# A change to a kernel

A Trainium2 kernel in raw Bass. Each change is traced through the code before it is run; then its result is given, and at the end why.

## The inputs

The reference program's inputs, by name, type and shape:

~~~text
L0_attn_x: float32 [1, 1024, 256]
L0_attn_Wq: float32 [16, 256, 16]
L0_attn_bq: float32 [16, 16]
L0_attn_Wk: float32 [16, 256, 16]
L0_attn_bk: float32 [16, 16]
L0_attn_Wv: float32 [16, 256, 16]
L0_attn_bv: float32 [16, 16]
L0_attn_Wo: float32 [256, 256]
L0_attn_bo: float32 [256]
L0_ffn_router_w: float32 [32, 256]
L0_ffn_router_b: float32 [32]
L0_ffn_gate_w: float32 [32, 192, 256]
L0_ffn_up_w: float32 [32, 192, 256]
L0_ffn_down_w: float32 [32, 256, 192]
L0_ffn_shared_gate_w: float32 [192, 256]
L0_ffn_shared_up_w: float32 [192, 256]
L0_ffn_shared_down_w: float32 [256, 192]
L1_attn_wq: float32 [256, 256]
L1_attn_wk: float32 [256, 256]
L1_attn_wv: float32 [256, 256]
L1_attn_wo: float32 [256, 256]
L1_ffn_w_norm: float32 [256]
L1_ffn_w_router: float32 [256, 32]
L1_ffn_w_gate: float32 [32, 256, 176]
L1_ffn_w_up: float32 [32, 256, 176]
L1_ffn_w_down: float32 [32, 176, 256]
L1_ffn_sw_gate: float32 [256, 704]
L1_ffn_sw_up: float32 [256, 704]
L1_ffn_sw_down: float32 [704, 256]
L1_ffn_w_shared_gate: float32 [256, 1]
~~~

## The kernel

This version passes the check below. Parts that the changes do not touch are left out, as marked.

~~~python
import numpy as np
import concourse.bass as bass
from concourse import mybir
from contextlib import ExitStack
F32 = mybir.dt.float32
BF16 = mybir.dt.bfloat16
I32 = mybir.dt.int32
U32 = mybir.dt.uint32
ALU = mybir.AluOpType
ACT = mybir.ActivationFunctionType
AX = mybir.AxisListType
P = 128
T = 1024
NT = T // P
D = 256
KD = D // P
H = 16
DH = D // H
HG = 4
NG = H // HG
CH = 512
NC = T // CH
TPC = CH // P
E = 32
K = 4
SCALE = DH ** -0.5
LN_EPS = 1e-5
RMS_EPS = 1e-6
BIG = 1.0e30
SKIP = float(1 << 20)
CAP = 128
PARTS = 3
Q_PARTS = (0, 0, 0, 1, 1, 1, 2)
K_PARTS = (0, 1, 2, 0, 1, 2, 0)
COPY_ORDER = (((0, 0), (0, 1), (1, 0), (0, 2), (1, 1), (1, 2)), ((0, 0), (1, 0), (0, 1), (1, 1), (0, 2), (1, 2)))
LIST_AFTER = (3, 7)
HM = H // KD
NPROD = 7
KQ = NPROD * DH
NSH = 2
KX = KQ + NSH
GP = HG * DH
INTER = (192, 176)
SHARED = (192, 704)
HALF = P // 2
FULL = 1
SFULL = tuple(w // P for w in SHARED)
UPC = 2 * FULL + 1
EW = KD * UPC * P + D
SHARED_AT = (0, NC * (SFULL[0] + 1))
TILES = (64, 32)
E0 = (0, TILES[0])
NR = (E, E + 1)
RING = 4
ROW_RING = 8
OUT_RING = 4
SPARE = 16
QUARTERS = 4
QT = NT // QUARTERS
R0 = (0, TILES[0] // ROW_RING)
W0 = (0, TILES[0] // RING)
SLOTS_AT = D
GATES_AT = D + K
W = D + 2 * K
def exp_steps():
    out = [(0, b) for b in range(TPC)]
    for b in range(TPC):
        out += [(1, b), (1, TPC + b)]
    return out
STEPS = exp_steps()
NSTEP = len(STEPS)
def max_units():
    units = []
    for i in range(NT):
        if i >= TPC:
            units += [(0, i, hh, 1, 0, CH) for hh in range(HG)]
        w = (i % TPC + 1) * P
        n = {1: 4, 2: 2, 3: 1, 4: 1}[w // P]
        units += [(1, i, hh, n, (i // TPC) * CH, w) for hh in range(0, HG, n)]
    return units
MAX_UNITS = max_units()
NMAX = len(MAX_UNITS)
CHUNK_UNITS = [sum(u[1] < TPC * (c + 1) for u in MAX_UNITS) for c in range(NC)]
RB = 3
PB = 3
OWN_RATE, NEXT_RATE = 5, (5, 4, 4, 4)
OWN_AHEAD, NEXT_AHEAD = 6, 10
LATE_K = {4: (6, 0), 7: (6, 1), 10: (7, 0), 13: (7, 1)}
ROWS_AT = (6, NSTEP - 2)
# ... lines 90 to 94 left out
    for st in range(last + 2):
# ... lines 96 to 125 left out
SCHEDULE = schedule()
UNITS = [x for x in SCHEDULE if x[0] in ("max", "rows", "turn")]
UNIT_NO = {x: n for n, x in enumerate(UNITS)}
EMPTIED = [sum(y[0] != "rows" for y in UNITS[:n + 1]) for n in range(len(UNITS))]
ROWS_DONE = [sum(y[0] == "rows" for y in UNITS[:n + 1]) for n in range(len(UNITS))]
DIAGONAL = [b >= TPC * c for c, b in STEPS]
def masked_steps(st):
    g, s = divmod(st, NSTEP)
    return g * sum(DIAGONAL) + sum(DIAGONAL[:s + 1])
NORMS = (("attention0a", TPC), ("attention0b", TPC), ("output0", NT), ("experts0", TPC), ("sum0", NT),
         ("attention1", TPC), ("output1", NT), ("experts1", NT), ("sum1", NT))
SCALED = {name: n + 1 for n, (name, _) in enumerate(NORMS)}
NORMED = {name: sum(t for _, t in NORMS[:n]) for n, (name, _) in enumerate(NORMS)}
DVE_PARTS = ((0, 0), (0, 1))
POOL_PARTS = ((1, 0), (1, 1))
TURNS = tuple(f"{x}{L}" for L in range(2) for x in ("a", "y", "f"))
def turned(tag):
    return KD * TURNS.index(tag)
class Chain:
    def __init__(self, eng, sem):
        self.eng, self.sem, self.n = eng, sem, 0
    def step(self, ins):
        self.n += 1
        ins.then_inc(self.sem, 1)
    def wait(self, back=0):
        self.eng.wait_ge(self.sem, self.n - back)
    def link(self, ins):
        self.step(ins)
        self.wait()
def build(nc, a, out):
    ctx = ExitStack()
    with ctx:
        sems = {}
        def S(name):
            if name not in sems:
                sems[name] = ctx.enter_context(nc.semaphore(name))
            return sems[name]
        def left(L, m, j, part):
            who, those = ("pool", POOL_PARTS) if (m, j) in POOL_PARTS else ("dve", DVE_PARTS)
            return S(f"left{part}_{who}"), len(those) * L + those.index((m, j)) + 1
        def max_rows(eng, L, g, c):
            for j in range(NSH):
                eng.dma_start(QA[KQ + j:KQ + j + 1, HG * g:HG * (g + 1), c * CH:(c + 1) * CH],
                              mT[HG * j:HG * (j + 1), c * CH:(c + 1) * CH]).then_inc(S(f"max_rows{L}_{c}"), 16)
        def take_part(eng, L, m, j, part):
            eng.wait_ge(S(f"parts_p{part}_{L}"), 2 * m + j + 1)
            q = qkf(m, j)
            eng.tensor_tensor(q if part == 1 else by_rows(part_of(m, j, 2)), q, by_rows(part_of(m, j, part - 1)),
                              ALU.subtract)\
               .then_inc(left(L, m, j, part)[0], 1)
        def sb(name, shape, dt=F32):
            return ctx.enter_context(nc.sbuf_tensor(name, shape, dt))
        token_rows = [nc.dram_tensor(f"token_rows{L}", (T, W), F32).ap() for L in range(2)]
        outs = [nc.dram_tensor(f"outs{L}", (K * T + SPARE * TILES[0], D), F32).ap() for L in range(2)]
        xres = sb("xres", [P, NT, D])
        xn = sb("xn", [P, NT, W])
        xT = sb("xT", [P, KD, T])
        hb = sb("hb", [P, NT, D])
        identf = sb("identf", [P, P])
        identb = sb("identb", [P, P], BF16)
        mask_q = sb("mask_q", [P, P], BF16)
        before = sb("before", [P, P], BF16)
        ones = sb("ones", [P, P], BF16)
        stats = sb("stats", [P, NT, 6])
        mv = sb("mv", [P, NT, 2])
# ... lines 191 to 200 left out
        bias_o2 = sb("bias_o2", [1, 2, D])
        cos_t = sb("cos_t", [P, T])
        sin_t = sb("sin_t", [P, T])
        V = sb("V", [P, NT, H, 32])
# ... lines 205 to 209 left out
        QA = sb("QA", [P, H, T], BF16)
        KA = sb("KA", [P, H, T], BF16)
        X = sb("X", [P, 10240])
        def by_rows(t):
            return t.rearrange("p (c n) -> p c n", n=D)
        qk_first = w_sgu[:, :, :].rearrange("p k n -> p (k n)")[:, 0:2 * T].rearrange("p (j c n) -> p j c n", j=2, n=D)
        parts_first = X[:, 7168:10240].bitcast(BF16).rearrange("p (j r t) -> p j r t", j=2, r=PARTS)
        parts_k = sb("parts_k", [P, PARTS, T], BF16)
        parts_q = w_sdn[:, :, :].rearrange("p c n -> p (c n)").bitcast(BF16).rearrange("p (r t) -> p r t", r=PARTS)
        def qkf(m, j):
            return xn[:, TPC * j:TPC * (j + 1), 0:D] if m else qk_first[:, j, :, :]
        def part_of(m, j, part):
            return (parts_first[:, j, part, :], (parts_q, parts_k)[j][:, part, :])[m]
        probs = X[:, 0:PB * 2048].rearrange("p (n h t) -> p n h t", n=PB, h=HG)
        pv_sb = X[:, PB * 2048:PB * 2048 + 1024].rearrange("p (n t) -> p n t", n=2)
        y = hb
        swapped = X[:, 0:2 * T].rearrange("p (a t) -> p a t", a=2)
        by_cos = X[:, 2 * T:4 * T].rearrange("p (a t) -> p a t", a=2)
        rden = sb("rden", [P, 2, TPC, HG])
        mx = sb("mx", [P, 2, NT, HG])
        nb = sb("nb", [P, NT, NSH, HG], BF16)
        mT = sb("mT", [NSH * HG, T], BF16)
        acts = QA[:, :, :].rearrange("p h t -> p (h t)").bitcast(F32)
        KAf = KA[:, :, :].rearrange("p h t -> p (h t)").bitcast(F32)
        erows = X[:, 0:OUT_RING * D].rearrange("p (r n) -> p r n", r=OUT_RING)
        rowsT = X[:, 1088:1600].rearrange("p (r k n) -> p r k n", r=2, k=KD)
        eact = X[:, 1600:2112].rearrange("p (r n) -> p r n", r=2)
        esilu = X[:, 2112:2624].rearrange("p (r n) -> p r n", r=2)
        ssilu = X[:, 3072:4096].rearrange("p (r n) -> p r n", r=2)
        shout = X[:, 4096:6144].rearrange("p (t n) -> p t n", t=NT)
        Vall = V[:, :, :, :].rearrange("p a b c -> p (a b c)")
        sums = [t.rearrange("p (t n) -> p t n", t=NT) for t in
                (X[:, 6144:8192], X[:, 8192:10240], Vall[:, 0:2048], Vall[:, 2048:4096])]
        onehot = X[:, 8192:9216].rearrange("p (t k e) -> p t k e", t=NT, k=K)
# ... lines 244 to 249 left out
        def token_parts(L):
            return Vf[:, 2048:2048 + NT * K * TILES[L]].bitcast(BF16)\
                .rearrange("p (t k a n) -> p t k a n", t=NT, k=K, a=2)
        in_tile = X[:, 9216:10240].bitcast(BF16).rearrange("p (t k n) -> p t k n", t=NT, k=K)
# ... lines 254 to 266 left out
        iota_t = sb("iota_t", [P, TILES[0]])
        iota_p = sb("iota_p", [P, P], BF16)
        after_end = sb("after_end", [E, TILES[0]], BF16)
        upto = sb("upto", [E, 2, E], BF16)
        upto_n = sb("upto_n", [E, 2 * E], BF16)
        lev = sb("lev", [P, NT])
        lg = sb("lg", [P, NT, E + 1])
        top = sb("top", [P, NT, 8])
        tix = sb("tix", [P, NT, 8], U32)
        tixf = sb("tixf", [P, NT, K])
        picked = sb("picked", [P, NT, E], BF16)
        gate = sb("gate", [P, NT, K])
        gall = sb("gall", [P, NT, E])
        gsum = sb("gsum", [P, NT])
        sgate = sb("sgate", [P, NT])
        cnt = sb("cnt", [E, 1])
        levels = sb("levels", [E, NT])
        ntile = sb("ntile", [E, 1])
        tbeg = sb("tbeg", [P, E])
        tend = sb("tend", [E, 1])
        dest = sb("dest", [P, NT, E])
        slot = sb("slot", [P, NT, K])
        slot_i = X[:, 2944:2944 + NT * K].bitcast(I32).rearrange("p (t k) -> p t k", t=NT)
        place_i = X[:, 2752:2752 + NT * K].bitcast(I32).rearrange("p (t k) -> p t k", t=NT)
        tile_i = X[:, 2784:2784 + NT * K].bitcast(I32).rearrange("p (t k) -> p t k", t=NT)
        place = X[:, 2816:2816 + NT * K // 2].bitcast(BF16).rearrange("p (t k) -> p t k", t=NT)
        tile_no = X[:, 2848:2848 + NT * K].rearrange("p (t k) -> p t k", t=NT)
        texp_i = sb("texp_i", [1, TILES[0]], I32)
        ps = ctx.enter_context(nc.psum_tensor("ps", [P, 8, CH], F32))
        block = ctx.enter_context(nc.Block())
        @block.sync
        def _(sp):
# ... lines 299 to 302 left out
            def attention_weights(L):
                sp.dma_start(w_qkv[:, :, :, :], a[f"qkv{L}"].rearrange("a (k p) n -> p a k n", p=P))\
                  .then_inc(S(f"w_qkv{L}"), 16)
            def output_weights(L):
                sp.dma_start(w_o[:, :, :], a[f"wo{L}"].rearrange("(k p) n -> p k n", p=P)).then_inc(S(f"w_o{L}"), 16)
            def row_of(dst, name, sem):
                n = dst.shape[1]
                sp.dma_start(dst[:, :], a[name].rearrange("(o n) -> o n", o=1).broadcast_to([P, n])).then_inc(sem, 16)
            def expert_constants(L):
                n, f = (2 * SFULL[L] + 1) * P, SFULL[L]
                sp.dma_start(w_rt[:, :, 0:NR[L]], a[f"router{L}"].rearrange("(k p) n -> p k n", p=P))\
                  .then_inc(S(f"w_router{L}"), 16)
                sp.dma_start(w_sgu[:, :, 0:n], a[f"sgu{L}"]).then_inc(S(f"w_shared{L}"), 16)
                sp.dma_start(w_sdn[:, 0:f, :], a[f"sdn{L}"][0:f * P, :].rearrange("(c p) n -> p c n", p=P))\
                  .then_inc(S(f"w_shared{L}"), 16)
                sp.dma_start(w_sdn[0:SHARED[L] - f * P, f, :], a[f"sdn{L}"][f * P:SHARED[L], :])\
                  .then_inc(S(f"w_shared{L}"), 16)
            def zero_outs():
                for k in range(K):
                    sp.dma_start(outs[1][k * T:(k + 1) * T, :].rearrange("(t p) d -> p t d", p=P),
                                 empty[:, 0:D].rearrange("p (o d) -> p o d", o=1).broadcast_to([P, NT, D]))\
                      .then_inc(S("outs_zero"), 16)
            attention_weights(0)
            sp.dma_start(bias_qkv[:, :, :], a["bqkv"]).then_inc(S("bias_qkv"), 16)
            for L in range(2):
# ... lines 328 to 332 left out
                for x in range(NSH):
                    sp.dma_start(KA[KQ + x:KQ + x + 1, :, :], ones[:, :]).then_inc(S(f"k_ones{L}"), 16)
                for m in range(KD):
                    for e in range(2):
# ... lines 337 to 348 left out
                for g in range(NG):
                    for c in range(NC if g else 0):
                        sp.wait_ge(S(f"maxT{L}"), NC * g + c + 1)
                        max_rows(sp, L, g, c)
                        if g == 1 and c == 0:
                            output_weights(L)
                            if L == 0:
# ... lines 356 to 358 left out
                                row_of(w_nm, "w_norm", S("bias_o"))
                                sp.dma_start(cos_t[:, :], a["cos"]).then_inc(S("rope"), 16)
                                sp.dma_start(sin_t[:, :], a["sin"]).then_inc(S("rope"), 16)
                                sp.wait_ge(S("empty"), 1)
# ... lines 363 to 368 left out
                def weights_in(r, e):
                    sp.dma_start(w_ex[:, r, :], a[f"ex{L}"][bass.ds(e, 1)].rearrange("o p n -> (o p) n"))\
                      .then_inc(S(f"w_ex_{r}"), 16)
                    sp.dma_start(w_rest[0:HALF, r, :], a[f"dn{L}"][bass.ds(e, 1)].rearrange("o p n -> (o p) n"))\
                      .then_inc(S(f"w_rest_{r}"), 16)
                def expert_of(i):
                    return i if L == 1 else sp.value_load(texp_i[0:1, bass.ds(i, 1)], min_val=0, max_val=E - 1)
                def rows_out():
                    by_token = token_rows[L].rearrange("(t p) n -> p t n", p=P)
                    if L == 0:
                        sp.wait_ge(S("normed"), NORMED["experts0"] + TPC)
                        sp.wait_ge(S("normed_dve"), TPC)
                    else:
                        sp.wait_ge(S("xn_f1"), NT)
                    sp.dma_start(by_token[:, :, 0:D], xn[:, :, 0:D]).then_inc(S("rows_out"), 16)
                    sp.wait_ge(S(f"slot_no{L}"), 1)
                    sp.dma_start(by_token[:, :, D:W], xn[:, :, D:W]).then_inc(S("rows_out"), 16)
# ... lines 386 to 411 left out
        def _(pool):
# ... lines 413 to 418 left out
            for t in (identf, identb, mask_q):
                ch.step(pool.memset(t[:, :], 0.0))
            for t in (before, ones, ones_row):
                ch.step(pool.memset(t[:, :], 1.0))
            ch.step(pool.memset(upto[:, :, :], 1.0))
# ... lines 424 to 444 left out
                ch.step(pool.affine_select(out=upto[:, x, :], in_=upto[:, x, :], compare_op=ALU.is_ge, fill=0.0,
                                           base=x - 1, pattern=[[1, E]], channel_multiplier=-1))
            ch.wait()
            pool.memset(empty[:, 0:1], 0.0).then_inc(S("consts"), 1)
            pool.wait_ge(S("consts"), 1)
            for L in range(2):
                if L == 1:
                    pool.wait_ge(S("e_down"), TILES[0])
                if L == 0:
                    ch.link(pool.memset(V[:, :, :, DH + 1:], 0.0))
                    pool.memset(V[:, :, :, DH:DH + 1], 1.0).then_inc(S("v_pad"), 1)
                else:
                    pool.wait_ge(*left(1, 0, 1, 2))
                    for j in range(2):
                        pool.wait_ge(S("qk_sb1"), (2 + j + 1) * NC)
                        ch.step(pool.tensor_tensor(by_rows(by_cos[:, j, :]), qkf(1, j), by_rows(cos_t[:, :]), ALU.mult))
                        pool.wait_ge(S("swapped"), j + 1)
                        ch.link(pool.tensor_tensor(by_rows(swapped[:, j, :]), by_rows(swapped[:, j, :]),
                                                   by_rows(sin_t[:, :]), ALU.mult))
                        pool.tensor_tensor(qkf(1, j), by_rows(by_cos[:, j, :]), by_rows(swapped[:, j, :]), ALU.add)\
                            .then_inc(S("roped"), 1)
                for j in range(2):
                    take_part(pool, L, 1, j, 1)
                for st in range(NG * NSTEP):
                    c, b = STEPS[st % NSTEP]
                    if not DIAGONAL[st % NSTEP]:
                        continue
                    if st in (1, 2):
                        take_part(pool, L, 1, st - 1, 2)
                    off = b * P - c * CH
                    block_p = probs[:, st % PB, :, off:off + P]
                    pool.wait_ge(S(f"exp{L}"), 2 * st + 2)
                    pool.affine_select(out=block_p, in_=block_p, compare_op=ALU.is_ge, fill=0.0, base=0,
                                       pattern=[[0, HG], [1, P]], channel_multiplier=-1).then_inc(S(f"masked{L}"), 1)
                pool.wait_ge(S(f"attn_proj{L}"), NT)
                ch.link(pool.memset(rows, 0.0))
                f = SFULL[L]
                pool.memset(acts[HALF:P, f * T:(f + 1) * T], 0.0).then_inc(S("zero_rest"), 1)
                pool.memset(w_sdn[HALF:P, f, :], 0.0).then_inc(S("zero_rest"), 1)
                pool.memset(eact[HALF:P, :, P:2 * P], 0.0).then_inc(S("zero_rest"), 1)
                pool.memset(w_rest[HALF:P, :, :], 0.0).then_inc(S("zero_rest"), 1)
                def rows_in(i):
                    r = i % ROW_RING
                    if i >= ROW_RING:
                        pool.wait_ge(S("e_tr"), E0[L] + i - ROW_RING + 1)
                        pool.wait_ge(S("e_pick"), E0[L] + i - ROW_RING + 1)
                    pool.indirect_dma_start(
                        out=rows[:, r, :], out_offset=None, in_=token_rows[L],
                        in_offset=bass.IndirectOffsetOnAxis(ap=row_of_slot[L][:, i:i + 1], axis=0),
                        bounds_check=T - 1, oob_is_err=False).then_inc(S(f"rows_{r}"), 16)
                def rows_to_outs(i):
                    pool.wait_ge(S("e_sb"), E0[L] + i + 1)
                    pool.indirect_dma_start(
                        out=outs[L], out_offset=bass.IndirectOffsetOnAxis(ap=token[L][:, i:i + 1], axis=0),
                        in_=erows[:, i % OUT_RING, :], in_offset=None,
                        bounds_check=K * T + SPARE * TILES[0] - 1, oob_is_err=False).then_inc(S(f"written_{i % OUT_RING}"), 16)
# ... lines 501 to 511 left out
        def _(pe):
            pe.wait_ge(S("consts"), 1)
            def turn_out(tag, n):
                return S("xT_act" if n == 0 else "xT_dve"), turned(tag) + KD
            def transposes(tag, src, ready):
                for n in range(NC):
                    pe.wait_ge(*ready[n])
                    for k in range(KD):
                        for i in range(TPC):
                            mm = pe.transpose(ps[:, KD * n + k, i * P:(i + 1) * P],
                                              src[:, TPC * n + i, k * P:(k + 1) * P], identf[:, :])
                        mm.then_inc(S("turned"), 1)
            for L in range(2):
# ... lines 525 to 528 left out
                def qk_product(u, k):
                    m, j, n = u // 4, u // 2 % 2, u % 2
                    if k == 0 and m == 0:
                        pe.wait_ge(*turn_out(f"a{L}", n))
                    elif k == 0:
                        pe.wait_ge(S(f"v_sb{L}"), 2 * (u - 4) + 2)
                    mm = pe.matmul(ps[:, 4 + u % 4, :], w_qkv[:, j, k, m * P:(m + 1) * P],
                                   xT[:, k, n * CH:(n + 1) * CH], start=(k == 0), stop=(k == KD - 1))
                    if k == KD - 1:
                        mm.then_inc(S(f"qk_ps{L}"), 1)
                def qk_unit(u):
                    for k in range(KD):
                        qk_product(u, k)
# ... lines 542 to 552 left out
                def unit(x):
# ... lines 554 to 583 left out
                    mm.then_inc(S(f"unit{L}"), 1)
                def scores(st, p):
                    g, s = divmod(st, NSTEP)
                    c, b = STEPS[s]
# ... lines 588 to 590 left out
                    if st >= 1:
                        pe.wait_ge(S(f"exp{L}"), 2 * st + p - 1)
                    for x in range(2):
                        h = HG * g + 2 * p + x
                        mm = pe.matmul(ps[:, 4 + 2 * p + x, off:CH], KA[0:KX, h, b * P:(b + 1) * P],
                                       QA[0:KX, h, c * CH + off:(c + 1) * CH], start=True, stop=True)
                    mm.then_inc(S(f"sc{L}"), 1)
                def weigh(st):
                    g, s = divmod(st, NSTEP)
                    c, b = STEPS[s]
                    off = max(0, b * P - c * CH)
                    n = NC * g + c
                    pe.wait_ge(S(f"exp{L}"), 2 * st + 2)
                    if DIAGONAL[s]:
                        pe.wait_ge(S(f"masked{L}"), masked_steps(st))
                    if b == 0 and n >= 1:
                        pe.wait_ge(S(f"pv_sb{L}"), n)
# ... lines 608 to 611 left out
                def seed_output(bank):
                    pe.matmul(ps[:, bank, :], ones_row[:, :], bias_o2[:, :, :], start=True, stop=False)
# ... lines 614 to 664 left out
                def shared_up(u):
                    n, j = divmod(u, nsc)
                    if u >= 2:
                        pe.wait_ge(S(f"s_act{L}"), u - 1)
                    for x in range(2 if j < SFULL[L] else 1):
                        col = (x * SFULL[L] + j if j < SFULL[L] else 2 * SFULL[L]) * P
                        for k in range(KD):
                            mm = pe.matmul(ps[:, 2 * (u % 2) + x, :], w_sgu[:, k, col:col + P],
                                           xT[:, k, n * CH:(n + 1) * CH], start=(k == 0), stop=(k == KD - 1))
                    mm.then_inc(S("s_gu"), 1)
# ... lines 675 to 696 left out
                def list_tokens():
                    wide = 2 * TILES[L]
                    parts = token_parts(L)
                    for q in range(QUARTERS):
                        pe.wait_ge(S("token_hi"), NT * L + QT * (q + 1))
                        pe.wait_ge(S("listed"), 2 * QUARTERS * L + 2 * (q + 1))
                        for i in range(QT * q, QT * (q + 1)):
                            for k in range(K):
                                mm = pe.matmul(ps[:, 5, 2 * P:2 * P + wide], at_place[:, i, k, :],
                                               parts[:, i, k, :, :].rearrange("p a n -> p (a n)"),
                                               start=(i == 0 and k == 0), stop=(i == NT - 1 and k == K - 1))
                    mm.then_inc(S("token_ps"), 1)
# ... lines 709 to 714 left out
                def shared_down(i):
                    pe.wait_ge(S(f"s_act{L}"), nsc * (i // TPC + 1))
                    if i >= 2:
                        pe.wait_ge(S("sh_sb"), NT * L + i - 1)
                    for j in range(nsc):
                        mm = pe.matmul(ps[:, 6 + i % 2, 0:D], actv[:, j, i * P:(i + 1) * P], w_sdn[:, j, :],
                                       start=(j == 0), stop=(j == nsc - 1))
                    mm.then_inc(S("sh_down"), 1)
                for i in range(NT if L == 0 else TPC):
                    shared_down(i)
                def e_transpose(blk, r, first):
                    i = blk * ROW_RING + r
                    pe.wait_ge(S(f"rows_{r}"), 16 * (R0[L] + blk + 1))
                    if not (first and r < 2):
                        pe.wait_ge(S("rowsT"), E0[L] + i - 1)
                    for k in range(KD):
                        mm = pe.transpose(ps[:, r % 2, k * P:(k + 1) * P], rows[:, r, k * P:(k + 1) * P], identf[:, :])
                    mm.then_inc(S("e_tr"), 1)
# ... lines 733 to 745 left out
                def e_down(blk, r, first):
                    i = blk * ROW_RING + r
                    w = r % RING
                    pe.wait_ge(S("e_act"), 2 * (E0[L] + i) + 2)
                    pe.wait_ge(S(f"w_rest_{w}"), 16 * (W0[L] + blk * (ROW_RING // RING) + r // RING + 1))
                    if not (first and r < 2):
                        pe.wait_ge(S("e_sb"), E0[L] + i - 1)
                    pe.matmul(ps[:, 4 + r % 2, 0:D], eact[:, r % 2, 0:P], w_ex[:, w, KD * UPC * P:EW],
                              start=True, stop=False)
                    mm = pe.matmul(ps[:, 4 + r % 2, 0:D], eact[:, r % 2, P:2 * P], w_rest[:, w, :],
                                   start=False, stop=True)
                    mm.then_inc(S("e_down"), 1)
                def e_block(blk, first, last):
                    for r in range(ROW_RING):
                        if not (last and r == ROW_RING - 1):
                            e_transpose(blk + (r + 1) // ROW_RING, (r + 1) % ROW_RING, first and r + 1 < ROW_RING)
                        e_up(blk, r, first)
                        if not (first and r == 0):
                            e_down(blk + (-1 if r == 0 else 0), (r - 1) % ROW_RING, first)
# ... lines 765 to 776 left out
        def _(act):
            for L in range(2):
                def xT_copy(tag):
                    for k in range(KD):
                        act.wait_ge(S("turned"), NC * turned(tag) + k + 1)
                        if tag == "y0":
                            ins = nc.scalar.activation(xT[:, k, 0:CH], ps[:, k, :], ACT.Identity,
                                                       bias=bias_qkv[:, 2, k:k + 1])
                        else:
                            ins = nc.scalar.activation(xT[:, k, 0:CH], ps[:, k, :], ACT.Copy)
                        ins.then_inc(S("xT_act"), 1)
                def norm(i, dst, src):
                    nc.scalar.activation(dst, src, ACT.Identity, bias=shift[:, i:i + 1], scale=rstd[:, i:i + 1])\
                      .then_inc(S("normed"), 1)
                if L == 1:
                    act.wait_ge(S("summed0"), NC)
                    nc.scalar.activation(V[:, :, :, DH + 1:].rearrange("p t h d -> p (t h) d"),
                                         empty[:, 0:1].rearrange("p (a b) -> p a b", a=1)
                                         .broadcast_to([P, NT * H, 32 - DH - 1]), ACT.Copy).then_inc(S("v_pad"), 1)
                    nc.scalar.activation(V[:, :, :, DH:DH + 1].rearrange("p t h d -> p (t h d)"), ones[:, 0:NT * H], ACT.Copy)\
                      .then_inc(S("v_pad"), 1)
                for n in range(NC if L == 0 else 1):
                    act.wait_ge(S("scaled"), SCALED["attention0a"] + n if L == 0 else SCALED["attention1"])
                    for i in range(TPC * n, TPC * (n + 1)):
                        norm(i, xn[:, i, 0:D], xres[:, i, :])
                xT_copy(f"a{L}")
                if L == 0:
                    act.wait_ge(S("bias_qkv"), 16)
                def qk_out(u):
                    m, j, n = u // 4, u // 2 % 2, u % 2
                    act.wait_ge(S(f"qk_ps{L}"), u + 1)
                    dst = qkf(m, j)[:, 2 * n:2 * n + 2, :]
                    src = by_rows(ps[:, 4 + u % 4, :])
                    if L == 0:
                        ins = nc.scalar.activation(dst, src, ACT.Identity, bias=bias_qkv[:, j, m:m + 1])
                    else:
                        ins = nc.scalar.activation(dst, src, ACT.Copy)
                    ins.then_inc(S(f"qk_sb{L}"), 1)
                def split(m, j, part):
                    n = 2 * m + j
                    if part == 0 and L == 0:
                        act.wait_ge(S(f"qk_sb{L}"), (n + 1) * NC)
                    if part == 0 and L == 1:
                        act.wait_ge(S("roped"), n + 1)
                    if part == 1:
                        act.wait_ge(*left(L, m, j, 1))
                    nc.scalar.activation(by_rows(part_of(m, j, part)), qkf(m, j), ACT.Copy)\
                      .then_inc(S(f"parts_p{part + 1}_{L}"), 1)
                def v_out(q):
                    act.wait_ge(S(f"v_ps{L}"), 2 * q + 2)
                    for i in (2 * q, 2 * q + 1):
                        nc.scalar.activation(V[:, i, :, 0:DH],
                                             ps[:, 4 + q, i % 2 * D:(i % 2 + 1) * D].rearrange("p (h d) -> p h d", h=H),
                                             ACT.Copy).then_inc(S(f"v_sb{L}"), 1)
                if L == 0:
                    qk_out(0)
                    qk_out(1)
                    split(0, 0, 0)
                    qk_out(2)
                    split(0, 0, 1)
                    qk_out(3)
                    split(0, 1, 0)
                    split(0, 1, 1)
                    for q in range(4):
                        v_out(q)
                    qk_out(4)
                    qk_out(5)
                    split(1, 0, 0)
                    qk_out(6)
                else:
                    for u in range(4):
                        qk_out(u)
                    split(0, 0, 0)
                    v_out(0)
                    v_out(1)
                    split(0, 0, 1)
                    v_out(2)
                    v_out(3)
                    split(0, 1, 0)
                    qk_out(4)
                    split(0, 1, 1)
                    for u in range(5, 8):
                        qk_out(u)
                def exps(st, p):
                    c, b = STEPS[st % NSTEP]
                    off = max(0, b * P - c * CH)
                    act.wait_ge(S(f"sc{L}"), 2 * st + p + 1)
                    if p == 0 and st >= PB:
                        act.wait_ge(S(f"pv{L}"), st - PB + 1)
                    nc.scalar.activation(probs[:, st % PB, 2 * p:2 * p + 2, off:CH], ps[:, 4 + 2 * p:6 + 2 * p, off:CH],
                                         ACT.Exp, scale=SCALE).then_inc(S(f"exp{L}"), 1)
                def pv_copy(n):
                    g, c = divmod(n, NC)
                    act.wait_ge(S(f"pv{L}"), NSTEP * g + (TPC if c == 0 else NSTEP))
                    if n >= 2:
                        act.wait_ge(S(f"unit{L}"), UNIT_NO[("turn", n - 2)] + 1)
                    nc.scalar.activation(pv_sb[:, n % 2, :], ps[:, RB, :], ACT.Copy).then_inc(S(f"pv_sb{L}"), 1)
                for x in SCHEDULE:
                    if x[0] == "score":
                        exps(*x[1:])
                        if x[1:] == (0, 1):
                            split(1, 0, 1)
                            split(1, 1, 1)
                    elif x[0] == "rows":
                        _, g, c = x
                        act.wait_ge(S(f"unit{L}"), UNIT_NO[x] + 1)
                        if g >= 1:
                            act.wait_ge(S(f"max_rows{L}_{c}"), 16 * NSH * g)
                        nc.scalar.activation(mT[:, c * CH:(c + 1) * CH], ps[0:NSH * HG, UNIT_NO[x] % RB, :],
                                             ACT.Copy).then_inc(S(f"maxT{L}"), 1)
                        if g == 0:
                            act.wait_ge(S(f"maxT{L}"), c + 1)
                            max_rows(act, L, 0, c)
                        if (g, c) == (0, 0):
                            if L == 0:
                                qk_out(7)
                            else:
                                split(1, 0, 0)
                            split(1, 1, 0)
                    elif x[0] == "weigh":
                        g, s = divmod(x[1], NSTEP)
                        if s in (TPC - 1, NSTEP - 1):
                            pv_copy(NC * g + (s == NSTEP - 1))
                xT_copy(f"y{L}")
                act.wait_ge(S("scaled"), SCALED[f"output{L}"])
                for i in range(NT):
                    norm(i, hb[:, i, :], ps[:, 4 + i // 2, i % 2 * D:(i % 2 + 1) * D])
                act.wait_ge(S("scaled"), SCALED[f"experts{L}"])
                for i in range(TPC if L == 0 else NT):
                    norm(i, xn[:, i, 0:D] if L == 0 else hb[:, i, :], xres[:, i, :])
                xT_copy(f"f{L}")
                srest, erest = SHARED[L] - SFULL[L] * P, HALF
                nsc = SFULL[L] + 1
                act.wait_ge(S(f"less_top{L}"), 1 + L)
                nc.scalar.activation(gate[:, :, :], gate[:, :, :], ACT.Exp).then_inc(S(f"gate_exp{L}"), 1)
                if L == 1:
                    nc.scalar.activation(gall[:, :, :], gall[:, :, :], ACT.Exp).then_inc(S(f"gate_exp{L}"), 1)
                    nc.scalar.activation(sgate[:, :], lg[:, :, E], ACT.Tanh, scale=0.5).then_inc(S("sgate"), 1)
                parts = token_parts(L)
# ... lines 916 to 937 left out
                def e_tile(blk, r, first):
                    i = blk * RING + r
                    act.wait_ge(S("e_tr"), E0[L] + i + 1)
                    if not (first and r < 2):
                        act.wait_ge(S("e_up"), E0[L] + i - 1)
                    nc.scalar.activation(rowsT[:, r % 2, :, :].rearrange("p k n -> p (k n)"),
                                         ps[:, r % 2, 0:D], ACT.Copy).then_inc(S("rowsT"), 1)
                def e_silu(blk, r, first):
                    i = blk * RING + r
                    act.wait_ge(S("e_up"), E0[L] + i + 1)
                    if not (first and r < 2):
                        act.wait_ge(S("e_act"), 2 * (E0[L] + i - 1))
                    nc.scalar.activation(esilu[:, r % 2, 0:P], ps[:, 2 + r % 2, 0:P], ACT.Silu).then_inc(S("e_silu"), 1)
                    nc.scalar.activation(esilu[HALF:HALF + erest, r % 2, P:2 * P], ps[0:erest, 2 + r % 2, 2 * P:3 * P],
                                         ACT.Silu).then_inc(S("e_silu"), 1)
                def e_block(blk, first, last):
                    for r in range(RING):
                        if not (last and r == RING - 1):
                            e_tile(blk + (r + 1) // RING, (r + 1) % RING, first and r + 1 < RING)
                        e_silu(blk, r, first)
# ... lines 958 to 966 left out
        def _(dve):
            ch = Chain(dve, S("dve_own"))
            v = nc.vector
            def inv_sqrt(dst, src, eps, t0, t1):
                y, half, sq, big = (t[:, t0:t1] for t in (dst, rs_half, rs_sq, rs_big))
                ch.step(v.tensor_scalar(sq, src, eps, None, ALU.add))
                ch.link(v.tensor_scalar(half, src, eps, -0.5, ALU.add, ALU.mult))
                ch.link(v.tensor_scalar(y.bitcast(I32), sq.bitcast(I32), -0.5, float(0x5F3759DF), ALU.mult, ALU.add))
                ch.step(v.tensor_tensor(sq, y, y, ALU.mult))
                ch.link(v.tensor_scalar(big, y, 1.5, None, ALU.mult))
                ch.link(v.tensor_tensor(sq, sq, half, ALU.mult))
                ch.link(v.scalar_tensor_tensor(sq, sq, 5.0 / 3.0, sq, ALU.add, ALU.mult))
                ch.link(v.scalar_tensor_tensor(y, sq, 1.25, big, ALU.add, ALU.mult))
                ch.link(v.tensor_tensor(sq, y, y, ALU.mult))
                ch.link(v.tensor_tensor(sq, sq, half, ALU.mult))
                ch.link(v.scalar_tensor_tensor(y, sq, 1.5, y, ALU.add, ALU.mult))
            def scales(t0, t1):
                ch.wait()
                for i in range(t0, t1):
                    ch.step(v.bn_aggr(mv[:, i, :], stats[:, i, :]))
                ch.wait()
                inv_sqrt(rstd, mv[:, t0:t1, 1], LN_EPS, t0, t1)
                v.scalar_tensor_tensor(shift[:, t0:t1], mv[:, t0:t1, 0], -1.0, rstd[:, t0:t1], ALU.mult, ALU.mult)\
                 .then_inc(S("scaled"), 1)
            def add_normed(stage, src, last=False):
                for i in range(NT):
                    dve.wait_ge(S("normed"), NORMED[stage] + i + 1)
                    ins = v.tensor_tensor(xres[:, i, :], xres[:, i, :], src[:, i, :], ALU.add)
                    if last:
                        ins.then_inc(S("final"), 1)
# ... lines 997 to 1005 left out
            def norm_second_half():
                for i in range(TPC, NT):
                    v.tensor_scalar(xn[:, i, 0:D], xres[:, i, :], mv[:, i, 0:1], rstd[:, i:i + 1],
                                    ALU.subtract, ALU.mult).then_inc(S("normed_dve"), 1)
            def xT_copy(tag):
                for k in range(KD):
                    dve.wait_ge(S("turned"), NC * turned(tag) + KD + k + 1)
                    if tag == "y0":
                        dve.wait_ge(S("bias_qkv"), 16)
                        ins = v.tensor_scalar(xT[:, k, CH:T], ps[:, KD + k, :], bias_qkv[:, 2, k:k + 1], None, ALU.add)
                    else:
                        ins = v.tensor_copy(xT[:, k, CH:T], ps[:, KD + k, :])
                    ins.then_inc(S("xT_dve"), 1)
            halves = (list(range(0, TPC)), list(range(TPC, NT)))
            for L in range(2):
                for n in range(NC if L == 0 else 0):
                    dve.wait_ge(S(f"x_in{n}"), 16)
                    for i in halves[n]:
                        ch.step(v.bn_stats(stats[:, i, :], xres[:, i, :]))
                    scales(TPC * n, TPC * (n + 1))
                if L == 1:
                    norm_second_half()
                xT_copy(f"a{L}")
                def turn_pairs(j, m):
                    swap = [x ^ HG for x in range(32)]
                    return v.stream_shuffle(by_rows(swapped[:, j, :]), qkf(m, j), swap)
                if L == 1:
                    dve.wait_ge(S("rope"), 32)
                    for j in range(2):
                        q, by_sin = qkf(0, j), by_rows(swapped[:, j, :])
                        dve.wait_ge(S("qk_sb1"), (j + 1) * NC)
                        ch.link(turn_pairs(j, 0))
                        if j == 1:
                            take_part(dve, 1, 0, 0, 1)
                        ch.step(v.tensor_tensor(by_sin, by_sin, by_rows(sin_t[:, :]), ALU.mult))
                        ch.link(v.tensor_tensor(by_rows(by_cos[:, j, :]), q, by_rows(cos_t[:, :]), ALU.mult))
                        v.tensor_tensor(q, by_rows(by_cos[:, j, :]), by_sin, ALU.add).then_inc(S("roped"), 1)
                if L == 0:
                    take_part(dve, 0, 0, 0, 1)
                take_part(dve, L, 0, 0, 2)
                take_part(dve, L, 0, 1, 1)
                take_part(dve, L, 0, 1, 2)
                def turn_later(j):
                    dve.wait_ge(S("qk_sb1"), (2 + j + 1) * NC)
                    turn_pairs(j, 1).then_inc(S("swapped"), 1)
                if L == 1:
                    turn_later(0)
# ... lines 1053 to 1088 left out
                scales(0, NT)
                add_normed(f"output{L}", hb)
                if L == 0:
                    norm_second_half()
                if L == 1:
# ... lines 1094 to 1097 left out
                    for i in range(NT):
                        dve.wait_ge(S("normed"), NORMED["experts1"] + i + 1)
                        v.scalar_tensor_tensor(xn[:, i, 0:D], hb[:, i, :], msq[:, i:i + 1], w_nm[:, :],
                                               ALU.mult, ALU.mult).then_inc(S("xn_f1"), 1)
                xT_copy(f"f{L}")
                if L == 0:
                    dve.wait_ge(S("bias_o"), 48)
                for n, tiles in enumerate(halves):
# ... lines 1106 to 1108 left out
                    if L == 0:
                        ch.link(v.tensor_tensor(
                            lg[:, t0:t1, 0:E], lps,
                            b_rt[:, :].rearrange("p (o e) -> p o e", o=1).broadcast_to([P, TPC, E]), ALU.add))
                    else:
                        ch.link(v.tensor_copy(lg[:, t0:t1, :], lps))
# ... lines 1115 to 1129 left out
                    with nc.allow_low_precision(reason="zeros and ones"):
                        v.tensor_reduce(picked[:, t0:t1, :], onehot[:, t0:t1].rearrange("p t k e -> p t e k"), AX.X,
                                        ALU.add).then_inc(S(f"picked{L}"), 1)
                srest, erest = SHARED[L] - SFULL[L] * P, HALF
                nsc = SFULL[L] + 1
                actv = acts[:, 0:nsc * T].rearrange("p (c t) -> p c t", c=nsc)
                def shared_mult(u):
                    n, j = divmod(u, nsc)
                    dve.wait_ge(S("s_silu"), SHARED_AT[L] + u + 1)
                    if j < SFULL[L]:
                        ins = v.tensor_tensor(actv[:, j, n * CH:(n + 1) * CH], ps[:, 2 * (u % 2) + 1, :],
                                              ssilu[:, u % 2, :], ALU.mult)
                    else:
                        up = slice(HALF, HALF + srest)
                        ins = v.tensor_tensor(actv[0:srest, j, n * CH:(n + 1) * CH], ps[up, 2 * (u % 2), :],
                                              ssilu[up, u % 2, :], ALU.mult)
                    ins.then_inc(S(f"s_act{L}"), 1)
# ... lines 1147 to 1192 left out
                def token_lo(q):
                    those = slice(QT * q, QT * (q + 1))
                    v.tensor_scalar(parts[:, those, :, 1, :], (in_tile if L == 0 else onehot)[:, those, :, :],
                                    own_first[:, 0:1], None, ALU.mult).then_inc(S("listed"), 1)
                def at_places(q):
                    those = slice(QT * q, QT * (q + 1))
                    v.tensor_tensor(at_place[:, those, :, :],
                                    iota_p[:, :].rearrange("p (a b n) -> p a b n", a=1, b=1).broadcast_to([P, QT, K, P]),
                                    place[:, those, :].rearrange("p t (k o) -> p t k o", o=1)
                                    .broadcast_to([P, QT, K, P]), ALU.is_equal).then_inc(S("listed"), 1)
                def tokens():
                    n = TILES[L]
                    less, fill, token_row = token_less[:, 0:n], filler[:, 0:n], token_rows_i[:, 0:n]
                    dve.wait_ge(S("token_ps"), L + 1)
                    ch.link(v.tensor_copy(fill, ps[:, 5, 2 * P + n:2 * P + 2 * n]))
                    ch.link(v.tensor_tensor(less, ps[:, 5, 2 * P:2 * P + n], fill, ALU.add))
                    ch.link(v.scalar_tensor_tensor(fill, less, 0.0, spare_row[:, 0:n], ALU.is_equal, ALU.mult))
                    ch.link(v.scalar_tensor_tensor(token[L][:, :], less, float(K * T), fill, ALU.add, ALU.add))
                    ch.step(v.tensor_scalar(token_row, token[L][:, :], T - 1, None, ALU.bitwise_and))
                    ch.link(v.tensor_scalar(fill, less, 0.0, row_limit[:, 0:1], ALU.is_equal, ALU.mult))
                    v.tensor_tensor(row_of_slot[L][:, :], token_row, fill, ALU.add).then_inc(S("tokens"), 1)
                if L == 0:
                    dve.wait_ge(S("texp_ps"), 1)
# ... lines 1216 to 1236 left out
                else:
# ... lines 1238 to 1246 left out
                    def gated(tiles):
                        for i in tiles:
                            dve.wait_ge(S("sh_down"), NT + i + 1)
                            v.scalar_tensor_tensor(shout[:, i, :], ps[:, 6 + i % 2, 0:D], sgate[:, i:i + 1], hb[:, i, :],
                                                   ALU.mult, ALU.add).then_inc(S("sh_sb"), 1)
                    gated(range(TPC))
                ch.link(v.tensor_copy(own[:, :], own_first[:, :]))
                def e_pick(blk, r):
                    dve.wait_ge(S(f"rows_{r}"), 16 * (R0[L] + blk + 1))
                    v.scalar_tensor_tensor(mine[:, r % RING, :], rows[:, r, SLOTS_AT:GATES_AT], own[:, r:r + 1],
                                           rows[:, r, GATES_AT:W], ALU.is_equal, ALU.mult).then_inc(S("e_pick"), 1)
                def e_gate(blk, r):
                    i = blk * ROW_RING + r
                    dve.wait_ge(S("e_pick"), E0[L] + i + 1)
                    v.tensor_reduce(egate[:, r % RING:r % RING + 1], mine[:, r % RING, :], AX.X, ALU.add)\
                     .then_inc(S("e_gate"), 1)
                def e_mult(blk, r, first):
                    i = blk * ROW_RING + r
                    dve.wait_ge(S("e_silu"), 2 * (E0[L] + i) + 2)
                    if not (first and r < 2):
                        dve.wait_ge(S("e_down"), E0[L] + i - 1)
                    v.tensor_tensor(eact[:, r % 2, 0:P], ps[:, 2 + r % 2, P:2 * P], esilu[:, r % 2, 0:P], ALU.mult)\
                     .then_inc(S("e_act"), 1)
                    up = slice(HALF, HALF + erest)
                    v.tensor_tensor(eact[0:erest, r % 2, P:2 * P], ps[up, 2 + r % 2, 2 * P:3 * P],
                                    esilu[up, r % 2, P:2 * P], ALU.mult).then_inc(S("e_act"), 1)
                def e_out(blk, r, first):
                    i = blk * ROW_RING + r
                    dve.wait_ge(S("e_down"), E0[L] + i + 1)
                    dve.wait_ge(S("e_gate"), E0[L] + i + 1)
                    if not (first and r < OUT_RING):
                        dve.wait_ge(S(f"written_{r % OUT_RING}"),
                                    16 * (E0[L] // OUT_RING + ROW_RING // OUT_RING * blk + r // OUT_RING))
                    v.tensor_scalar(erows[:, r % OUT_RING, :], ps[:, 4 + r % 2, 0:D], egate[:, r % RING:r % RING + 1], None,
                                    ALU.mult).then_inc(S("e_sb"), 1)
                def e_block(blk, first, last):
                    for r in range(ROW_RING):
                        e_pick(blk, r)
                        e_mult(blk, r, first)
                        e_gate(blk, r)
                        if not (first and r == 0):
                            e_out(blk + (-1 if r == 0 else 0), (r - 1) % ROW_RING, first)
                    if not last:
                        v.tensor_scalar(own[:, :], own[:, :], float(ROW_RING * P), None, ALU.add).then_inc(S("own"), 1)
                        dve.wait_ge(S("own"), L * (TILES[0] // ROW_RING - 1) + blk + 1)
                last = TILES[L] // ROW_RING - 1
# ... lines 1293 to 1314 left out
def kernel(**inputs):
# ... lines 1316 to 1320 left out
    def by_four(w):
        s = w.shape[:-1]
        return np.swapaxes(w.reshape(s + (NG, HG, DH)), -1, -2).reshape(s + (D,))
# ... lines 1324 to 1335 left out
    def up(gate, upw):
        n = gate.shape[-1] // P * P
        fill = [(0, 0)] * (gate.ndim - 1) + [(0, HALF - (gate.shape[-1] - n))]
        both = np.concatenate([gate[..., :n], upw[..., :n], np.pad(gate[..., n:], fill), np.pad(upw[..., n:], fill)],
                              axis=-1)
        return np.swapaxes(both.reshape(both.shape[:-2] + (KD, P, both.shape[-1])), -3, -2)
    def expert(gate, upw, down):
        return np.concatenate([up(gate, upw).reshape(E, P, -1), down[:, :P]], axis=-1)
# ... lines 1344 to 1356 left out
    d["cos"] = np.tile(np.repeat(np.cos(ang).T, HG, axis=0), (2, 1)).astype(np.float32)
    d["sin"] = np.tile(np.repeat((np.sin(ang) * sign).T, HG, axis=0), (2, 1)).astype(np.float32)
    nc = bacc.Bacc("TRN2", target_bir_lowering=False, num_devices=1)
    arrays, args = {}, {}
    for name, x in d.items():
        x = np.ascontiguousarray(x)
        arrays[f"in_{name}"] = x
        args[name] = nc.dram_tensor(f"in_{name}", x.shape, mybir.dt.from_np(x.dtype), kind="ExternalInput").ap()
    out = nc.dram_tensor("out_x", (T, D), F32, kind="ExternalOutput").ap()
# ... lines 1366 to 1369 left out
~~~

## The check

Each version is built for the chip and then run in the instruction-level simulator with its race detector on. The run must end, and the outputs must be finite and agree with the reference within bounds. A version can fail by a data race, a semaphore race, a deadlock, NaN or inf, wrong values, a read of memory that it has not written, or a refusal by the build. The simulator fills memory that was never written with NaN and refuses most reads of bytes that still belong to an earlier tile.

## Change 1, to the kernel above

~~~diff
--- before.py
+++ after.py
@@ -279,6 +279,7 @@
         gall = sb("gall", [P, NT, E])
         gsum = sb("gsum", [P, NT])
         sgate = sb("sgate", [P, NT])
+        exp_of_one = sb("exp_of_one", [P, 1])
         cnt = sb("cnt", [E, 1])
         levels = sb("levels", [E, NT])
         ntile = sb("ntile", [E, 1])
@@ -469,8 +470,8 @@
                     c, b = STEPS[st % NSTEP]
                     if not DIAGONAL[st % NSTEP]:
                         continue
-                    if st in (1, 2):
-                        take_part(pool, L, 1, st - 1, 2)
+                    if st in (2, 3):
+                        take_part(pool, L, 1, st - 2, 2)
                     off = b * P - c * CH
                     block_p = probs[:, st % PB, :, off:off + P]
                     pool.wait_ge(S(f"exp{L}"), 2 * st + 2)
@@ -789,6 +790,7 @@
                     nc.scalar.activation(dst, src, ACT.Identity, bias=shift[:, i:i + 1], scale=rstd[:, i:i + 1])\
                       .then_inc(S("normed"), 1)
                 if L == 1:
+                    nc.scalar.activation(exp_of_one[:, :], ones[:, 0:1], ACT.Exp)
                     act.wait_ge(S("summed0"), NC)
                     nc.scalar.activation(V[:, :, :, DH + 1:].rearrange("p t h d -> p (t h) d"),
                                          empty[:, 0:1].rearrange("p (a b) -> p a b", a=1)
@@ -874,9 +876,10 @@
                 for x in SCHEDULE:
                     if x[0] == "score":
                         exps(*x[1:])
-                        if x[1:] == (0, 1):
-                            split(1, 0, 1)
-                            split(1, 1, 1)
+                        if L == 1 and x[1:] == (0, 1):
+                            split(1, 1, 0)
+                        if x[1:] in ((1, 1), (2, 1)):
+                            split(1, x[1] - 1, 1)
                     elif x[0] == "rows":
                         _, g, c = x
                         act.wait_ge(S(f"unit{L}"), UNIT_NO[x] + 1)
@@ -890,9 +893,9 @@
                         if (g, c) == (0, 0):
                             if L == 0:
                                 qk_out(7)
+                                split(1, 1, 0)
                             else:
                                 split(1, 0, 0)
-                            split(1, 1, 0)
                     elif x[0] == "weigh":
                         g, s = divmod(x[1], NSTEP)
                         if s in (TPC - 1, NSTEP - 1):
~~~

### Trace

1. The diff, in order.
- Allocation: adds `exp_of_one`, [P, 1] F32, 4 bytes per partition.
- Pool: `take_part(pool, L, 1, j, 2)` moves from st 1, 2 to st 2, 3. This touches `parts_p2_{L}`, `left2_pool`, xn, and `parts_q`/`parts_k`.
- ACT, L == 1: an Exp of `ones[:, 0:1]` into `exp_of_one`, with no increment.
- ACT, scores: at L = 1, `split(1, 1, 0)` now follows `exps(0, 1)`. `split(1, 0, 1)` now follows `exps(1, 1)`, and `split(1, 1, 1)` follows `exps(2, 1)`.
- ACT, rows (0, 0): `split(1, 1, 0)` stays there for L = 0 only.

2. `exp_of_one`. Is its operand written, and is the target shared? `ones` comes from a Pool `memset` before `consts`. PE waits `consts`, and ACT has run all of layer 0 behind PE's increments by this point. Nothing reads `exp_of_one`, and it is a separate tensor. An ACTIVATE from a bf16 SBUF column to an F32 SBUF column is an ordinary operand pair. The missing increment would matter if some other instruction read or wrote `exp_of_one`, and in the printed code none does. The growth is 4 bytes, so no space sum is formed; the total cannot be formed from the printed lines.

3. Counts of `parts_p1_1`. Does (1, 1) still arrive fourth? The first two splits precede the SCHEDULE loop. The third is `split(1, 0, 0)` at rows (0, 0), the fourth is after `exps(0, 1)`. The order holds only if rows (0, 0) precedes score (0, 1), and `schedule` is partly left out. The earlier version fixes this. Its `split(1, 0, 1)` after `exps(0, 1)` waits for `left(1, 1, 0, 1)`, which Pool raises only after `parts_p1_1 >= 3`. That third increment came from rows (0, 0) on the same ACT queue, so the reverse order would have hung. The count is consistent.

4. Can the Pool move hang? Before its st loop, Pool runs `take_part(pool, L, 1, 0, 1)` (needs `parts_p1` 3) and `(1, 1)` (needs 4). At L = 1 the fourth follows `exps(0, 1)`. That exp waits `sc1 >= 2`, and heads of group 0 lie in m = 0, so it needs none of the m = 1 parts.
- st = 0: Pool waits `exp1 >= 2` and masks.
- st = 1: `exp1 >= 4`, masks.
- st = 2: Pool waits `parts_p2 >= 3`, supplied after `exps(1, 1)`. That split waits `left1_pool` for (1, 0), already raised.
- st = 3: Pool waits `parts_p2 >= 4`, supplied after `exps(2, 1)`. `st >= PB` is false for st 0, 1 and 2, so those exps wait on no `pv`. `exps(3, 0)` waits `pv >= 1`, which needs only `masked` 1.
All of st 0 to 3 are diagonal, so both take_part calls are reached. The printed waits form no cycle. SP's copies of the m = 1 parts (lines 337 to 348) are left out.

5. What else did the wait in `split(1, 1, 0)` protect at L = 1? It contains `act.wait_ge(S("roped"), n + 1)` with n = 3, that is `roped >= 4`. Formerly ACT met it at rows (0, 0); now only after both exps of step 0. The scratch of the rope therefore needs checking against what those exps write.
- `swapped = X[:, 0:2 * T]`: j = 0 is columns 0 to 1023, j = 1 is 1024 to 2047.
- `by_cos = X[:, 2 * T:4 * T]`: j = 0 is 2048 to 3071, j = 1 is 3072 to 4095.
- `probs = X[:, 0:PB * 2048]`, four heads of 512 per slot. Slot 0 covers 0 to 2047; its heads 0, 1 are 0 to 1023 and heads 2, 3 are 1024 to 2047.

6. The first trip in numbers. `exps(0, 0)` writes `probs[:, 0, 0:2, 0:512]`, columns 0 to 1023, which is `swapped[:, 0, :]`. Its last Pool reader is the j = 0 add raising `roped` to 3. If rows (0, 0) comes before score (0, 0), `split(1, 0, 0)` has made ACT wait for 3. Step 0 reads the max rows in QA that rows (0, 0) produces, which points to that order. This overlap is covered.

`exps(0, 1)` writes `probs[:, 0, 2:4, 0:512]`, columns 1024 to 2047, exactly `swapped[:, 1, :]`. Pool's j = 1 trip does
`pool.tensor_tensor(by_rows(swapped[:, j, :]), by_rows(swapped[:, j, :]), ...sin_t...)`, then `pool.tensor_tensor(qkf(1, j), by_rows(by_cos[:, j, :]), by_rows(swapped[:, j, :]), ALU.add)`, which raises `roped` to 4. DVE's `turn_pairs(1, 1)` also writes those columns before it, raising `swapped` to 2.

7. Does another wait order Pool's j = 1 trip before `exps(0, 1)`? ACT's own waits before it are `qk_sb1` inputs through `qk_ps1`, `roped >= 3`, `unit1`, `maxT1` and `sc1 >= 2`. `roped >= 3` is raised before Pool begins j = 1. ACT's qk_out(7) gives Pool its permission to start j = 1 (`qk_sb1 >= 8`), which orders the start, not the finish.

On PE, the printed part of `scores` at st = 0 waits on nothing from Pool; lines 588 to 590 are left out, as are parts of `unit`. The m = 0 parts come through `left*_dve`, and the max units through DVE. Pool's later signals, `left1_pool` and `masked1`, are awaited after `exps(0, 1)`: `split(1, 0, 1)` now follows `exps(1, 1)`, and `masked` is for `weigh`. DVE's `swapped` increment shows its shuffle finished, but says nothing of Pool's multiply and add after it. The architecture page of the Trainium skill states that engines run in parallel and synchronise only through semaphores, so queue position on ACT orders nothing on Pool. No printed line orders these two accesses.

8. Is the next slot exposed? `exps(1, 0)` and `exps(1, 1)` write 2048 to 4095, the `by_cos` halves. ACT meets `split(1, 1, 0)` with `roped >= 4` before them, so that slot is closed. `exps(2, *)` writes 4096 to 6143, outside the rope scratch. `pv_sb` and `parts_first` start at 6144 and 7168. Only slot 0, heads 2 and 3, is open.

9. Layer 0. The rope branch is L = 1 only, so `swapped` has no Pool user there. `split(1, 1, 0)` keeps its place and waits `qk_sb0 >= 8` after `qk_out(7)`. The second splits move later and still wait `left1_pool`; the part buffers are distinct per (m, j, part). Layer 0 shows no fault.

10. Weighing. The counts agree and no printed cycle exists. The fault found is the write of X columns 1024 to 2047 by `exps(0, 1)` at L = 1, unordered with Pool's use of `swapped[:, 1, :]`, because the `roped >= 4` wait moved behind it. On an unlucky schedule the rotated keys would also be wrong, but the detector would meet the unordered pair first. The remaining doubt is an unseen wait in lines 588 to 590 or in the units. The forecast is a data race.

Verdict before the run: it fails with a data race (chance of passing: 13 in 100).

### Result

The version failed with a data race.

~~~text
RaceCondition: Single-core race (core 0)
WRITE(X) without proper synchronization with prior op READ(X) which is Pool instruction #207, but this WRITE is only synchronized with Pool instructions through #204.
Prior Instruction I-1281 :  PL TensorTensor wait:S[pool_own]>=29 out=[dt.float32@xn_set+1056:[[2112, 128], [264, 4], [1, 256]]] in=[dt.float32@X_set+3072:[[10240, 128], [1, 1024]], dt.float32@X_set+1024:[[10240, 128], [1, 1024]]] op=AluOpType.add  update:S[roped]++1
Current Instruction I-6222 : ACT Activation wait:S[sc1]>=2 out=[dt.float32@X_set+1024:[[10240, 128], [1, 1024]]] in=[dt.float32@ps_set+3072:[[4096, 128], [1, 1024]], 0, 0.25, 0] func=ActivationFunctionType.Exp  update:S[exp1]++1
~~~

## Trying a fix

Steps 6 and 7 found it: I-1281, Pool #207, is the j = 1 rope add reading `X_set+1024`; I-6222 is `exps(0, 1)` writing there behind only `sc1 >= 2`. Pool #204 fits `roped` 3. ACT needs `roped >= 4` before that write.

~~~diff
--- before.py
+++ after.py
@@ -876,7 +876,7 @@
                 for x in SCHEDULE:
                     if x[0] == "score":
-                        exps(*x[1:])
                         if L == 1 and x[1:] == (0, 1):
                             split(1, 1, 0)
+                        exps(*x[1:])
                         if x[1:] in ((1, 1), (2, 1)):
                             split(1, x[1] - 1, 1)
~~~

`split(1, 1, 0)` waits `roped >= 4`, so Pool's last use of `swapped[:, 1, :]` precedes `exps(0, 1)`. It stays later than rows (0, 0) and remains fourth in `parts_p1_1`; the second splits stay delayed. Pool's j = 1 rope needs no exp, as the passing kernel waited for it even earlier. No space or count changes. The left-out SP copies and schedule remain a modest risk, so passing is likely. Chance of passing: 90 in 100.

The patched version passed the check.

The pass confirms that `roped >= 4` ahead of `exps(0, 1)` closes the race (not run on a chip). It is a cure; it gives up overlap of that exp with Pool's j = 1 rope. A bare wait there, with the split left after, would serve. "behind only `sc1 >= 2`" is false: that is the instruction's own wait, and ACT was also ordered behind Pool through #204. The left-out SP risk was a guess.

## Why change 1 failed

The rule comes from the code: a write into shared scratch has to be ordered after the last use of those bytes by another engine. Here the fourth increment of `roped` does that; a wait on a signal that is itself ordered after that use would do as well. In the passing kernel `split(1, 1, 0)` stood in the rows (0, 0) branch, ahead of `exps(0, 1)`.

A chip could be harmed (not run): the architecture page of the Trainium skill says engines synchronise only through semaphores, so exponentials could overwrite sine products before the key add.

The trace in hindsight. Steps 5 to 7 decided it. The message settles the doubt about lines 588 to 590 and the units: nothing there orders the pair.

Step 8 is false where it says `exps(1, 0)` and `exps(1, 1)` "write 2048 to 4095": `off` is 128, so each head skips its first 128 columns and the first write starts at 2176. It is false again in "writes 4096 to 6143": `off` is 256, so the first column is 4352.

Step 6's order of rows (0, 0) before score (0, 0) rested on the partly printed `schedule`; the pass of the patched version, with no race at `exps(0, 0)`, agrees with it. Step 7's list of ACT's own waits is incomplete: it leaves out `v_ps1`, `left1_dve`, `summed0`, `scaled` and `turned`. The message shows that none of them covers Pool's j = 1 add, so its conclusion stands.

To carry over. When a wait moves later on an engine's queue, list the writes it used to precede, and check whether any lands in memory that the awaited engine may still be reading or writing, under the same view of the buffer or another, with no other wait to order the two.
